# Decoder layer: S5 mixing, cross-attention, feed-forward with butterfly-factored weights

A Trainium2 kernel in raw Bass, and a series of changes to it. Each change is traced through the code, then its result is given.

The kernel is written per engine: SP issues the DMAs, and PE, ACT, DVE and Pool each run their own program, ordered only by counting semaphores. The first phase, `s5_loop`, walks over the groups of 512 tokens; PE transposes and multiplies, ACT and DVE split each operand into a high and a low part for `split3`, and Pool, ACT and DVE meanwhile apply butterfly stages to the 16 columns of `xu` and `yd`. A fold phase then turns those columns into the up and down weights, which leave through `fold` to DRAM. After it `attn_loop` runs cross-attention over PSUM banks numbered by slots, and a feed-forward phase with `Gelu` ends the layer. Shared SBUF buffers and PSUM banks are handed from one engine to the next by waits such as `fold_pe`, `up_add` and `yd_loaded`.

## The inputs

The reference program's inputs, by name, type and shape:

~~~text
x: float32 [4, 2048, 512]
ctx_1024: float32 [4, 77, 512]
L0_attn_log_dt: float32 [64]
L0_attn_log_Lambda_real: float32 [64]
L0_attn_Lambda_imag: float32 [64]
L0_attn_V: complex64 [64, 64]
L0_attn_Vinv: complex64 [64, 64]
L0_xattn_Wq: float32 [512, 512]
L0_xattn_Wk: float32 [512, 512]
L0_xattn_Wv: float32 [512, 512]
L0_xattn_Wo: float32 [512, 512]
L0_ffn_W_exp: float32 [512, 2048]
L0_ffn_b_exp: float32 [2048]
L0_ffn_up_weights: float32 [11, 1024, 2, 2]
L0_ffn_up_bias: float32 [2048]
L0_ffn_down_weights: float32 [11, 1024, 2, 2]
L0_ffn_W_con: float32 [2048, 512]
L0_ffn_b_con: float32 [512]
L0_ffn_down_bias: float32 [512]
~~~

## The kernel

This version passes the check below. Parts that the changes do not touch are left out, as marked.

~~~python
import concourse.bass as bass
from concourse import mybir
from contextlib import ExitStack
import math
def decoder_layer(nc, x, ctxT, log_dt, log_re, lam_im, vt, vinv, wqT, wkT, wvT, woT, wexpT, bexp, upbias,
                  lo_up, lo_dn, hi_up, hi_dn, wcon, bcon, dbias, ident_in, out):
    F32, F32R, I32 = mybir.dt.float32, mybir.dt.float32r, mybir.dt.int32
    ALU = mybir.AluOpType
    ACT = mybir.ActivationFunctionType
    AX = mybir.AxisListType
    P = 128
    NB, S, D = x.shape
    HS = vt.shape[0]
    L = ctxT.shape[2] // x.shape[0]
    HID = wexpT.shape[0]
    NH = 16
    HD = D // NH
    KC = D // P
    HPC = P // HD
    CK = HPC * L
    KP = (CK + 2) // 3
    CKP = 3 * KP
    NJ = KC * 3
    V_AT = [0, 2 * HD, 5 * HD, 9 * HD]
    MC = HID // P
    LOS = 7
    HIS = 4
    LOW = lo_up.shape[1]
    GT = 512
    FOLD = 16
    T = GT // P
    NG = NB * S // GT
    GB = S // GT
    XW = D + 1
    XP = D + 2
    EPS = 1e-5
    SCALE = 1.0 / math.sqrt(HD)
    MAGIC = 1.5 * 2.0 ** 23
    C1, C2 = 6.28125, 0.001934051513671875
    C3 = 2 * math.pi - C1 - C2
    PI_CLAMP = 3.1415925
    LN2_HI, LN2_LO = 0.693145751953125, 1.428606765330187e-06
    EXP_SERIES = [1.0 / math.factorial(k) for k in range(7, 0, -1)]
    EXP_MAX = 87.0
    x_g = x.rearrange("t (g p) d -> g p t d", p=P)
    x1_d = nc.dram_tensor("x1_scratch", [NB * S, D], F32).ap()
    x2_d = nc.dram_tensor("x2_scratch", [NB * S, D], F32).ap()
# ... lines 48 to 51 left out
    kt_d = nc.dram_tensor("kt_scratch", [2, P, KC, NB * L], F32).ap()
    v_d = nc.dram_tensor("v_scratch", [2, L, NB, D], F32).ap()
    wu_d = nc.dram_tensor("wu_scratch", [MC, P, D], F32).ap()
    wd_d = nc.dram_tensor("wd_scratch", [MC, P, D], F32).ap()
# ... lines 56 to 59 left out
        def __init__(self, at):
            self.at = at
        def put(self, name, shape, dt):
            size = 4 * math.prod(shape[1:])
            t = nc.alloc_sbuf_tensor_at(name, shape, dt, offset=self.at)
            self.at += -(-size // 32) * 32
            return t
# ... lines 67 to 189 left out
    with ExitStack() as ctx:
        def sem(name):
            return ctx.enter_context(nc.semaphore(name))
        ps = ctx.enter_context(nc.psum_tensor("ps", [P, 8, 512], F32))
        s5_loaded, ident_loaded, kctx_loaded, wv_loaded = (
            sem(n) for n in ("s5_loaded", "ident_loaded", "kctx_loaded", "wv_loaded"))
        lo_loaded = [sem("lo_up_loaded"), sem("lo_dn_loaded")]
        xu_loaded = [sem(f"xu_loaded{q}") for q in range(4)]
        bias_loaded, hiw_loaded, yd_loaded = sem("bias_loaded"), sem("hiw_loaded"), sem("yd_loaded")
        s5_act, s5_dve, s5_pe = sem("s5_act"), sem("s5_dve"), sem("s5_pe")
        r_zero, r_hi, r_lo = sem("r_zero"), sem("r_hi"), sem("r_lo")
        kv_pe, kv_hi, kv_lo = sem("kv_pe"), sem("kv_hi"), sem("kv_lo")
        kt_stored, v_stored = sem("kt_stored"), sem("v_stored")
        lo_step, tup_ready, tdn_ready = sem("lo_step"), sem("tup_ready"), sem("tdn_ready")
        xu_pe, bup_pe, bup_back = sem("xu_pe"), sem("bup_pe"), sem("bup_back")
        xu_back = [sem("xu_back_act"), sem("xu_back_dve")]
        x_loaded, x1_stored = sem("x_loaded"), sem("x1_stored")
        ln_step, ln_var, ln_pow, ln_ready = sem("ln_step"), sem("ln_var"), sem("ln_pow"), sem("ln_ready")
        half_ready, xn1_ready = sem("half_ready"), sem("xn1_ready")
# ... lines 209 to 232 left out
        LN_STEPS = 4
        P_SLOT = {2: 0, 3: 4, 0: 14, 1: 21}
        O_SLOT = {2: 3, 3: 7, 0: 18, 1: 20}
        X_SLOT = (9, 11, 17, 19)
        V_SLOT = (8, 10, 12, 13)
        Q_SLOT = 24
        SLOT_GROUP = [-1] * 3 + [-2] + [-1] * 3 + [-2] + [-1, 1, -1, 1, -1, -1] + [0] * 3 + [1, -1, 1, -1] + [0] * 3 + [1] * 4
        SLOTS, HI_SLOTS = 28, 24
        hi_slot = lambda n: n - sum(o < n for o in O_SLOT.values())
        STEPS = MC + KC
        def after(eng, s, n):
            if not (isinstance(n, int) and n == 0):
                eng.wait_ge(s, n)
        class Link:
            def __init__(self, eng, s, n=0):
                self.eng, self.s, self.n = eng, s, n
            def __call__(self, ins, meanwhile=None):
                self.n = self.n + 1
                ins.then_inc(self.s, 1)
                if meanwhile:
                    meanwhile()
                self.eng.wait_ge(self.s, self.n)
        class Slots:
            def __init__(self, s, per):
                self.s, self.per, self.last = s, per, per - 1
            def start(self):
                self.last -= self.per
            def done(self, ins, n):
                ins.then_inc(self.s, n - self.last)
                self.last = n
        def attn_loop(eng, body):
            inside = lambda g: lambda d: 0 <= g + d < NG
            for g in (0, 1):
                body(g, inside(g))
            with eng.Fori(2, NG - 2) as g:
                body(g, lambda d: True)
            for g in range(NG - 2, NG + 2):
                body(g, inside(g))
# ... lines 271 to 279 left out
        def split3(pe, bank, parts, first=True, last=True):
            n = 3 * len(parts)
            i = 0
            for ah, al, bh, bl in parts:
                for a, b in ((ah, bh), (ah, bl), (al, bh)):
                    mm = pe.matmul(bank, a, b, start=first and i == 0, stop=last and i == n - 1)
                    i += 1
            return mm
        def pair(m, i, d):
            if m == 0:
                return 4 * i + 2 * d, 4 * i + 2 * d + 1, 2 * i + d
            if m == 1:
                return 4 * i + d, 4 * i + d + 2, 2 * i + d
            if m == 2:
                return i + 8 * d, i + 8 * d + 4, i + 4 * d
            return i + 4 * d, i + 4 * d + 8, i + 4 * d
        def s5_loop(eng, body, between=lambda m: None):
            for m in range(HIS):
                between(m)
                if m == 0:
                    body(0, 0, 0, True, True)
                with eng.Fori(1 if m == 0 else 0, GB if m < HIS - 1 else GB - 2) as i:
                    body(GB * m + i, m, i, True, True)
            body(NG - 2, HIS - 1, GB - 2, True, False)
            body(NG - 1, HIS - 1, GB - 1, False, False)
        def stored(sp, s, g):
            sp.wait_ge(s, (g + 1) * 16)
        block = ctx.enter_context(nc.Block())
        @block.sync
        def _(sp):
# ... lines 310 to 315 left out
            sp.dma_start(wv[:, :, :], rows(wvT)).then_inc(wv_loaded, 16)
            sp.dma_start(wgu[:, :], lo_up).then_inc(lo_loaded[0], 16)
            wexp_v = wexpT.rearrange("(c p) n -> p c n", p=P)
            for q in range(4):
                sp.dma_start(xu[:, 4 * q:4 * q + 4, 0:D], wexp_v[:, 4 * q:4 * q + 4, :]).then_inc(xu_loaded[q], 16)
                if q == 0:
                    sp.dma_start(xa[:, 0, :, :], x_g[0]).then_inc(x_loaded, 16)
            sp.dma_start(be[:, :], bexp).then_inc(bias_loaded, 16)
            sp.dma_start(ub[:, :], upbias).then_inc(bias_loaded, 16)
            sp.dma_start(ident[:, :], ident_in).then_inc(ident_loaded, 16)
            sp.dma_start(hiw[:, 0, :, :, :], hi_up).then_inc(hiw_loaded, 16)
            sp.dma_start(hiw[:, 1, :, :, :], hi_dn).then_inc(hiw_loaded, 16)
            yd_v = wcon.rearrange("(c p) n -> p c n", p=P)
            def load_yd(q):
                sp.dma_start(yd[:, 4 * q:4 * q + 4, :], yd_v[:, 4 * q:4 * q + 4, :]).then_inc(yd_loaded, 16)
            def load_x(g):
                sp.wait_ge(x_loaded, 16 * g)
                sp.dma_start(xa[:, g, :, :], x_g[g]).then_inc(x_loaded, 16)
            sp.wait_ge(kv_lo, KC)
            sp.dma_start(kt_d[0], raw(kth[:, :, :])).then_inc(kt_stored, 16)
            sp.dma_start(kt_d[1], raw(ktl[:, :, :])).then_inc(kt_stored, 16)
            load_yd(0)
            sp.wait_ge(kt_stored, 32)
            load_x(1)
            load_yd(1)
            sp.wait_ge(kv_lo, KC + NB)
            sp.dma_start(v_d[0], raw(vsh[:, :, :])).then_inc(v_stored, 16)
            sp.dma_start(v_d[1], raw(vsl[:, :, :])).then_inc(v_stored, 16)
            load_yd(2)
            sp.wait_ge(v_stored, 32)
            load_x(2)
            load_yd(3)
            load_x(3)
            sp.dma_start(wgd[:, :], lo_dn).then_inc(lo_loaded[1], 16)
            def s5_store(g):
                sp.wait_ge(x1_ready, KC * g + KC)
                sp.dma_start(x1_st[g], xa[:, g % 4, :, :]).then_inc(x1_stored, 16)
                stored(sp, x1_stored, g)
            with sp.Fori(0, NG - 4) as g:
                s5_store(g)
                sp.wait_ge(x_loaded, (g + 4) * 16)
                sp.dma_start(xa[:, g % 4, :, :], x_g[g + 4]).then_inc(x_loaded, 16)
            for g in range(NG - 4, NG):
                s5_store(g)
# ... lines 360 to 363 left out
            sp.dma_start(wq_raw[:, :, :], rows(wqT)).then_inc(wq_loaded, 16)
            def store_fold(half, d):
                for j in range(4):
                    for out in fold_out:
                        sp.wait_ge(out, 8 * half + 2 * j + 2)
                    four = slice(4 * j, 4 * j + 4)
                    sp.dma_start(d[four].rearrange("m p n -> p m n"), fold[:, four, :]).then_inc(fold_stored[j], 16)
            def load_k(b):
                for hl, t in ((0, kh), (1, kl)):
                    for h in range(HPC):
                        sp.dma_start(raw(t[h * HD:(h + 1) * HD, b % 2, :, h * L:(h + 1) * L]),
                                     kt_d[hl, h * HD:(h + 1) * HD, :, b * L:(b + 1) * L]).then_inc(k_loaded, 16)
            def load_v(b):
                for hl, t in ((0, vh), (1, vl)):
                    for h, r, n, c, at in pieces:
                        to = V_AT[c] + h * HD
                        src = v_d[hl, r:r + n, b, :].rearrange("k (f n) -> k f n", f=KC)
                        sp.dma_start(raw(t[at:at + n, :, to:to + HD]),
                                     src[:, :, h * HD:(h + 1) * HD]).then_inc(v_loaded, 16)
            def load_x1(g):
                sp.wait_ge(x1_loaded, g * 16)
                sp.dma_start(x1[:, g % 4, :, :], x1_ld[g]).then_inc(x1_loaded, 16)
            store_fold(0, wu_d)
            load_x1(2)
            sp.wait_ge(k_zero, 1)
            load_k(0)
            store_fold(1, wd_d)
            sp.wait_ge(v_zero, 1)
            load_v(0)
            sp.dma_start(wo_raw[:, :, :], rows(woT)).then_inc(wo_loaded, 16)
            sp.wait_ge(k_loaded, 16 * 2 * HPC)
            load_k(1)
            load_x1(3)
            def store_x2(g):
                sp.wait_ge(dve_slot, SLOTS * g + O_SLOT[3] + 1)
                sp.dma_start(x2_g[g - 2], x1[:, (g + 2) % 4, :, :]).then_inc(x2_stored, 16)
                sp.wait_ge(x2_stored, (g - 1) * 16)
            def turn(g):
                sp.wait_ge(x1_loaded, g * 16 + 32)
                store_x2(g)
                sp.dma_start(x1[:, (g + 2) % 4, :, :], x1_ld[g + 2]).then_inc(x1_loaded, 16)
# ... lines 405 to 421 left out
            for j in range(4):
                sp.wait_ge(fold_stored[j], 16 * 2)
            def load_w(ms):
                for m in ms:
                    for t, d in ((wu_raw, wu_d), (wd_raw, wd_d)):
                        sp.dma_start(t[m][:, :], d[m]).then_inc(w_loaded[m], 16)
# ... lines 428 to 444 left out
            def store_out(g):
                sp.wait_ge(out_ready, T * g + T)
                sp.dma_start(out_g[g], x2[:, g % 2, :, :]).then_inc(out_stored, 16)
                stored(sp, out_stored, g)
# ... lines 449 to 455 left out
        def _(pool):
            nc.gpsimd.memset(rh[:, :, :].bitcast(F32), 0.0)
            nc.gpsimd.memset(rl[:, :, :].bitcast(F32), 0.0).then_inc(r_zero, 1)
            link = Link(pool, lo_step)
            def paths(w, up, loaded, ready, stages=range(1, LOS)):
                pool.wait_ge(loaded, 16)
                for s in stages:
                    n = 2 ** s
# ... lines 464 to 473 left out
                    else:
                        ins.then_inc(ready, 1)
            paths(wgu, True, lo_loaded[0], tup_ready)
            nc.gpsimd.memset(mhalf[:, :], -0.5).then_inc(half_ready, 1)
            def rsqrt(n, read, count):
                after(pool, read, count)
                pool.wait_ge(half_ready, 1)
                pool.wait_ge(ln_var, n + 1)
                nc.gpsimd.tensor_tensor(rstd[:, :], var_e[:, :], mhalf[:, :], ALU.pow).then_inc(ln_pow, 1)
                pool.wait_ge(ln_pow, n + 1)
                nc.gpsimd.tensor_tensor(nmr[:, :], nmean[:, :], rstd[:, :], ALU.mult).then_inc(ln_ready, 1)
            rsqrt(0, xn1_ready, 0)
            rsqrt(1, xn1_ready, T)
            pool.wait_ge(yd_loaded, 16 * 4)
            def body(g, m, i, more, ahead):
                md = HIS - 1 - m
                after(pool, dn_b, 2 * g)
                after(pool, dn_a, 2 * g)
                pool.wait_ge(hiw_loaded, 32)
                for d in range(2):
                    ca, cb, q = pair(md, i, d)
                    nc.gpsimd.tensor_tensor(td[:, d, 1, :], yd[:, cb, :],
                                            hiw[:, 1, md, q, 2:3].broadcast_to([P, D]), ALU.mult).then_inc(dn_p, 1)
                pool.wait_ge(dn_p, 2 * g + 2)
                pool.wait_ge(dn_q, 2 * g + 2)
                if ahead:
                    rsqrt(g + 2, xn1_ready, T * (g + 2))
                for d in range(2):
                    ca, cb, q = pair(md, i, d)
                    nc.gpsimd.tensor_tensor(yd[:, ca, :], td[:, d, 0, :], td[:, d, 1, :], ALU.add).then_inc(dn_a, 1)
                for d in range(2 if more else 1):
                    ca, cb, q = pair(m, i, d)
                    for o, c in ((0, ca), (1, cb)):
                        pool.wait_ge(up_mul, 8 * g + 4 * d + 4)
                        pool.wait_ge(bup_back, 1)
                        nc.gpsimd.tensor_tensor(xu[:, c, 0:XW], tu[:, d, 2 * o, 0:XW], tu[:, d, 2 * o + 1, 0:XW],
                                                ALU.add).then_inc(up_add, 1)
            def down_paths(m):
                if m:
                    stages = {1: range(1, LOS - 2), 2: [LOS - 2], 3: [LOS - 1]}[m]
                    paths(wgd, False, lo_loaded[1], tdn_ready, stages)
            s5_loop(pool, body, down_paths)
            rsqrt(NG, xn1_ready, T * NG)
            pool.wait_ge(fold_pe, MC)
            pool.wait_ge(upb_ready, 1)
            nc.gpsimd.memset(kh[:, :, :, :].bitcast(F32), 0.0)
            nc.gpsimd.memset(kl[:, :, :, :].bitcast(F32), 0.0).then_inc(k_zero, 1)
            pool.wait_ge(fold_pe, 2 * MC)
            nc.gpsimd.memset(vh[:, :, :].bitcast(F32), 0.0)
            nc.gpsimd.memset(vl[:, :, :].bitcast(F32), 0.0)
            for e in es:
                z = nc.gpsimd.memset(e[:, :, CK:CKP], 0.0)
            z.then_inc(v_zero, 1)
            pool.wait_ge(v_zero, 1)
            def norm(g, has):
                if not has(0):
                    return
                if has(1):
                    rsqrt(NG + 1 + g, xn2_ready, g + 1)
                for t in range(T):
                    pool.wait_ge(rinv_ready, T * g + t + 1)
                    e = es[t % 2][:, :, 0:CK].rearrange("p f (h k) -> p f h k", k=L)
                    r = rinv[:, t % 2, :].rearrange("p (f h) -> p f h", f=KC)
                    for f in range(KC):
                        mul = nc.gpsimd.tensor_tensor(e[:, f], e[:, f], r[:, f].unsqueeze(2).broadcast_to([P, HPC, L]), ALU.mult)
                    mul.then_inc(p_ready, 1)
            attn_loop(pool, norm)
            rsqrt(2 * NG, xn2_ready, NG)
            pool.wait_ge(ob_loaded, 32)
            nc.gpsimd.tensor_tensor(ob[:, :], ob[:, :], ob2[:, :], ALU.add).then_inc(ob_ready, 1)
            pool.wait_ge(ob_ready, 1)
            def bias(g, more):
                pool.wait_ge(xn3_ready, g + 1)
                for t in range(T):
                    add = nc.gpsimd.tensor_tensor(x2[:, g % 2, t, :], x2[:, g % 2, t, :], ob[:, :], ALU.add)
                add.then_inc(x2b_ready, 1)
                if more:
                    rsqrt(2 * NG + 1 + g, xn3_ready, g + 1)
# ... lines 552 to 555 left out
        def _(act):
            A = nc.scalar.activation
# ... lines 558 to 561 left out
            def apply_tile(xs, xn, t):
                return A(xn[:, t, :], xs[:, t, :], ACT.Identity, bias=nmr[:, t:t + 1], scale=rstd[:, t:t + 1])
            def apply(xs, xn, ready):
                for t in range(T):
                    ins = apply_tile(xs, xn, t)
                ins.then_inc(ready, 1)
            def apply1(g):
                act.wait_ge(ln_ready, g + 1)
                after(act, t1_done, KC * g)
                for t in range(T):
                    apply_tile(xa[:, g % 4], xn1, t).then_inc(xn1_ready, 1)
            def hi1_piece(g, c):
                act.wait_ge(t1_done, KC * g + c + 1)
                A(xt1h[:, g % 2, c, :], ps[:, c, :], ACT.Copy).then_inc(hi1_done, 1)
            def hi1(g):
                for c in range(KC):
                    hi1_piece(g, c)
            for f in range(KC):
                act.wait_ge(kv_pe, f + 1)
                A(kth[:, f, :], ps[:, 4 + f, 0:NB * L], ACT.Copy).then_inc(kv_hi, 1)
            act.wait_ge(r_zero, 1)
            for k in range(NB):
                act.wait_ge(s5_pe, k + 1)
# ... lines 585 to 591 left out
                    apply1(0)
                act.wait_ge(kv_pe, KC + k + 1)
                A(vsh[:, k, :], ps[0:L, 4 + k, :], ACT.Copy).then_inc(kv_hi, 1)
            for c in range(0, MC, 2):
                act.wait_ge(xu_pe, c + 1)
                A(xu[:, c, 0:D], ps[:, 4 + c % 4, :], ACT.Copy).then_inc(xu_back[0], 1)
                n = c // 2 - (MC // 2 - 1 - KC)
                if 0 <= n < KC:
                    hi1_piece(0, n)
            apply1(1)
            act.wait_ge(v_stored, 32)
            act.wait_ge(hiw_loaded, 32)
            act.wait_ge(xu_back[1], MC // 2)
            act.wait_ge(bup_back, 1)
            def body(g, m, i, more, ahead):
                if more:
                    after(act, s5_done, KC * g)
                    hi1(g + 1)
                for d in range(2):
                    after(act, up_add, 4 * g)
                    ca, cb, q = pair(m, i, d)
                    for o in range(2):
                        A(tu[:, d, 2 * o, 0:XW], xu[:, ca, 0:XW], ACT.Copy, scale=hiw[:, 0, m, q, 2 * o:2 * o + 1]).then_inc(up_mul, 1)
                        A(tu[:, d, 2 * o + 1, 0:XW], xu[:, cb, 0:XW], ACT.Copy, scale=hiw[:, 0, m, q, 2 * o + 1:2 * o + 2]).then_inc(up_mul, 1)
                if ahead:
                    apply1(g + 2)
            s5_loop(act, body)
            act.wait_ge(up_add, 4 * NG)
            act.wait_ge(dn_a, 2 * NG)
            act.wait_ge(dn_b, 2 * NG)
            def fold_piece(n):
                act.wait_ge(fold_pe, n + 1)
                if n >= FOLD:
                    act.wait_ge(fold_stored[n % FOLD // 4], 16)
                A(fold[:, n % FOLD, :], ps[:, n % 8, :], ACT.Copy).then_inc(fold_out[0], 1)
            def apply2(g):
                act.wait_ge(ln_ready, NG + g + 1)
                apply(x1[:, g % 4], xn2, xn2_ready)
            for n in range(0, MC, 2):
                fold_piece(n)
                if n == 6:
                    apply2(0)
            for c in range(KC):
                act.wait_ge(pre_pe, c + 1)
                A(xt2h[:, c, :], ps[:, 4 + c, :], ACT.Copy).then_inc(pre_hi, 1)
            act.wait_ge(wq_loaded, 16)
            A(wqh[:, :, :], wq_raw[:, :, :], ACT.Copy).then_inc(wq_hi, 1)
            for n in range(MC, 2 * MC, 2):
                fold_piece(n)
            for c in range(KC):
                act.wait_ge(pre_pe, KC + c + 1)
                A(qh[:, c, :], ps[:, 4 + c, :], ACT.Copy).then_inc(pre_hi, 1)
            for j in range(4):
                act.wait_ge(fold_stored[j], 16 * 2)
            def apply3(g):
                act.wait_ge(ln_ready, 2 * NG + g + 1)
                apply(x2[:, g % 2], xn3, xn3_ready)
            def split_w(m):
                act.wait_ge(w_loaded[m], 32)
                A(wuh[m][:, :], wu_raw[m][:, :], ACT.Copy).then_inc(w_hi, 1)
                A(wdh[m][:, :], wd_raw[m][:, :], ACT.Copy).then_inc(w_hi, 1)
            his = Slots(act_hi, HI_SLOTS)
            def attn_act(g, has):
                his.start()
                if isinstance(g, int) and g == NG + 1:
                    for c in range(KC):
                        act.wait_ge(pre3_pe, c + 1)
                        A(xt3h[:, 0, c, :], ps[:, c, :], ACT.Copy).then_inc(pre3_hi, 1)
                    split_w(2)
                    split_w(3)
                def hi(out, n):
                    act.wait_ge(pe_slot, SLOTS * g + n + 1)
                    bank = ps[:, 4 + n % 4, :]
                    if len(out.shape) == 3:
                        bank = bank[0:KP].rearrange("p (j n) -> p j n", j=4)
                    his.done(A(out, bank, ACT.Copy), hi_slot(n))
                def hi_p(t, d):
                    if has(d):
                        for q in range(3):
                            hi(pth[:, 4 * q:4 * q + 4, t * P:(t + 1) * P], P_SLOT[t] + q)
                def hi_x(c):
                    if has(1):
                        hi(xt2h[:, c, :], X_SLOT[c])
                def hi_v(f):
                    if has(-1):
                        hi(aoh[:, f, :], V_SLOT[f])
                def hi_q(o):
                    if has(1):
                        hi(qh[:, o, :], Q_SLOT + o)
                def exp(t):
                    if has(0):
                        act.wait_ge(e_ready, T * g + t + 1)
                        e = es[t % 2][:, :, 0:CK]
                        A(e, e, ACT.Exp, scale=SCALE).then_inc(exp_done, 1)
# ... lines 686 to 714 left out
            def up_hi(g, k, n_gelu, m):
                bank = ps[:, 4 + (k + 2) % 4, :]
                act.wait_ge(pe_step, STEPS * g + k + 3)
                A(bank, bank, ACT.Gelu, bias=up_b[:, m:m + 1]).then_inc(act_gelu, 1)
                act.wait_ge(act_gelu, MC * g + n_gelu + 3)
                A(gth[:, m % 4, :], bank, ACT.Copy).then_inc(act_step, 1)
# ... lines 721 to 743 left out
        def _(dve):
            V = nc.vector
# ... lines 746 to 787 left out
            setup_steps = link.n
            def spread(xs, tiles):
                for t in tiles:
                    ins = V.bn_stats(st[:, t, :], xs[:, t, :])
                return ins
            def moments(n, others=(None,) * 4):
                link = Link(dve, ln_step, setup_steps + LN_STEPS * n + 1)
                if others[0]:
                    others[0]()
                dve.wait_ge(ln_step, setup_steps + LN_STEPS * n + 1)
                after(dve, ln_ready, n)
                V.tensor_tensor(msum[:, :], st[:, :, 1], st[:, :, 4], ALU.add)
                V.tensor_tensor(nsq[:, :], st[:, :, 1], st[:, :, 4], ALU.subtract)
                link(V.tensor_tensor(sq[:, :], st[:, :, 2], st[:, :, 5], ALU.add), others[1])
                V.tensor_scalar(nmean[:, :], msum[:, :], -0.5, None, ALU.mult)
                link(V.tensor_tensor(nsq[:, :], nsq[:, :], nsq[:, :], ALU.mult), others[2])
                link(V.scalar_tensor_tensor(sq[:, :], nsq[:, :], D / 4, sq[:, :], ALU.mult, ALU.add), others[3])
                V.tensor_scalar(var_e[:, :], sq[:, :], 1.0 / D, EPS, ALU.mult, ALU.add).then_inc(ln_var, 1)
            def stats(n, xs, *others):
                spread(xs, range(T)).then_inc(ln_step, 1)
                moments(n, *others)
            def stats1(g, *others):
                dve.wait_ge(x_loaded, 16 * g + 16)
                stats(g, xa[:, g % 4], *others)
            sub = lambda o, a, b: V.tensor_tensor(o, a, b.bitcast(F32), ALU.subtract)
            for f in range(KC):
                dve.wait_ge(kv_hi, f + 1)
                sub(ktl[:, f, :], ps[:, 4 + f, 0:NB * L], kth[:, f, :]).then_inc(kv_lo, 1)
            for k in range(NB):
                dve.wait_ge(s5_pe, k + 1)
# ... lines 818 to 820 left out
                dve.wait_ge(kv_hi, KC + k + 1)
                sub(vsl[:, k, :], ps[0:L, 4 + k, :], vsh[:, k, :]).then_inc(kv_lo, 1)
                if k == 1:
                    stats1(0)
            for k in range(NB):
                dve.wait_ge(r_hi, k + 1)
                for h in range(2):
                    half = slice(h * HS, (h + 1) * HS)
                    lo = V.scalar_tensor_tensor(rl[half, k, half], ps[half, k, 0:HS], 2.0,
                                                rh[half, k, half].bitcast(F32), ALU.mult, ALU.subtract)
                lo.then_inc(r_lo, 1)
            def lo1_piece(g, c):
                dve.wait_ge(hi1_done, KC * g + c + 1)
                sub(xt1l[:, g % 2, c, :], ps[:, c, :], xt1h[:, g % 2, c, :]).then_inc(lo1_done, 1)
            def lo1(g):
                for c in range(KC):
                    lo1_piece(g, c)
            for c in range(1, MC, 2):
                dve.wait_ge(xu_pe, c + 1)
                V.tensor_copy(xu[:, c, 0:D], ps[:, 4 + c % 4, :]).then_inc(xu_back[1], 1)
                n = c // 2
                if n == 2:
                    dve.wait_ge(x_loaded, 16 * 2)
                if 2 <= n < 2 + T:
                    ins = spread(xa[:, 1], [n - 2])
                if n == 1 + T:
                    ins.then_inc(ln_step, 1)
                if n == 2 + T:
                    moments(1)
                if n >= MC // 2 - KC:
                    lo1_piece(0, n - (MC // 2 - KC))
            dve.wait_ge(bup_pe, 1)
            V.tensor_copy(xu[:, :, D], ps[:, 4, 0:MC]).then_inc(bup_back, 1)
            dve.wait_ge(hiw_loaded, 32)
            dve.wait_ge(yd_loaded, 16 * 4)
            def body(g, m, i, more, ahead):
                md = HIS - 1 - m
                def product(d, r):
                    ca, cb, q = pair(md, i, d)
                    mul = V.tensor_scalar(td[:, d, 2 * r, :], yd[:, ca, :], hiw[:, 1, md, q, r:r + 1], None, ALU.mult)
                    if r == 1:
                        mul.then_inc(dn_q, 1)
                products = [lambda d=d, r=r: product(d, r) for d in range(2) for r in range(2)]
                after(dve, dn_a, 2 * g)
                after(dve, dn_b, 2 * g)
                if ahead:
                    stats1(g + 2, products)
                else:
                    for p in products:
                        p()
                for d in range(2):
                    ca, cb, q = pair(md, i, d)
                    dve.wait_ge(dn_p, 2 * g + d + 1)
                    dve.wait_ge(dn_q, 2 * g + d + 1)
                    V.scalar_tensor_tensor(yd[:, cb, :], yd[:, cb, :], hiw[:, 1, md, q, 3:4], td[:, d, 2, :],
                                           ALU.mult, ALU.add).then_inc(dn_b, 1)
                if more:
                    lo1(g + 1)
                for c in range(KC):
                    dve.wait_ge(s5_done, KC * g + c + 1)
                    xs = xa[:, g % 4, :, c * P:(c + 1) * P]
                    V.tensor_tensor(xs, xs, ps[:, 4 + c, :].rearrange("p (t n) -> p t n", t=T), ALU.add).then_inc(x1_ready, 1)
            s5_loop(dve, body)
            ca, cb, q = pair(HIS - 1, GB - 1, 1)
            dve.wait_ge(up_mul, 8 * NG)
            dve.wait_ge(bup_back, 1)
            for o, c in ((0, ca), (1, cb)):
                V.tensor_tensor(xu[:, c, 0:XW], tu[:, 1, 2 * o, 0:XW], tu[:, 1, 2 * o + 1, 0:XW], ALU.add).then_inc(up_add, 1)
            def spread2(g, tiles):
                if tiles[0] == 0:
                    dve.wait_ge(x1_loaded, 16 * g + 16)
                ins = spread(x1[:, g % 4], tiles)
                if tiles[-1] == T - 1:
                    ins.then_inc(ln_step, 1)
            def moments2(g):
                moments(NG + g)
            spread2(0, range(T))
            moments2(0)
            dve.wait_ge(up_add, 4 * NG)
            V.tensor_tensor(up_b[:, :], xu[:, :, D], ub[:, :], ALU.add).then_inc(upb_ready, 1)
            dve.wait_ge(dn_a, 2 * NG)
            def fold_piece(n):
                dve.wait_ge(fold_pe, n + 1)
                if n >= FOLD:
                    dve.wait_ge(fold_stored[n % FOLD // 4], 16)
                V.tensor_copy(fold[:, n % FOLD, :], ps[:, n % 8, :]).then_inc(fold_out[1], 1)
            for n in range(1, MC, 2):
                fold_piece(n)
            for c in range(KC):
                dve.wait_ge(pre_hi, c + 1)
                sub(xt2l[:, c, :], ps[:, 4 + c, :], xt2h[:, c, :]).then_inc(pre_lo, 1)
            dve.wait_ge(wq_hi, 1)
            sub(wql[:, :, :], wq_raw[:, :, :], wqh[:, :, :]).then_inc(wq_lo, 1)
            for n in range(MC + 1, 2 * MC, 2):
                fold_piece(n)
            spread2(1, range(T))
            for c in range(KC):
                dve.wait_ge(pre_hi, KC + c + 1)
                sub(ql[:, c, :], ps[:, 4 + c, :], qh[:, c, :]).then_inc(pre_lo, 1)
            for j in range(4):
                dve.wait_ge(fold_stored[j], 16 * 2)
            def stats3(g):
                dve.wait_ge(x2_loaded, 16 * g + 16)
                stats(2 * NG + g, x2[:, g % 2])
            def split_w(m):
                for i, (hi, lo, whole) in enumerate(((wuh, wul, wu_raw), (wdh, wdl, wd_raw))):
                    dve.wait_ge(w_hi, 2 * m + i + 1)
                    sub(lo[m][:, :], whole[m][:, :], hi[m][:, :]).then_inc(w_lo, 1)
            los = Slots(dve_slot, SLOTS)
            def attn_dve(g, has):
                los.start()
                def lo(out, hi, n):
                    dve.wait_ge(act_hi, HI_SLOTS * g + hi_slot(n) + 1)
                    bank = ps[:, 4 + n % 4, :]
                    if len(out.shape) == 3:
                        bank = bank[0:KP].rearrange("p (j n) -> p j n", j=4)
                    los.done(sub(out, bank, hi), n)
                def lo_p(t, d):
                    if has(d):
                        for q in range(3):
                            part = lambda w: w[:, 4 * q:4 * q + 4, t * P:(t + 1) * P]
                            lo(part(ptl), part(pth), P_SLOT[t] + q)
                def lo_x(c):
                    if has(1):
                        lo(xt2l[:, c, :], xt2h[:, c, :], X_SLOT[c])
                def lo_v(f):
                    if has(-1):
                        lo(aol[:, f, :], aoh[:, f, :], V_SLOT[f])
                def lo_q(o):
                    if has(1):
                        lo(ql[:, o, :], qh[:, o, :], Q_SLOT + o)
                def residual(t, d):
                    if has(d):
                        dve.wait_ge(pe_slot, SLOTS * g + O_SLOT[t] + 1)
                        xs = x1[:, (g + d + 4) % 4, t, :]
                        los.done(V.tensor_tensor(xs, xs, ps[:, 4 + O_SLOT[t] % 4, :], ALU.add), O_SLOT[t])
# ... lines 957 to 1026 left out
            def up_lo(g, k, m):
                dve.wait_ge(act_step, STEPS * g + k + 3)
                sub(gtl[:, m % 4, :], ps[:, 4 + (k + 2) % 4, :], gth[:, m % 4, :]).then_inc(dve_step, 1)
# ... lines 1030 to 1058 left out
        def _(pe):
            def two(bank, a, b, c, d):
                pe.matmul(bank, a, b, start=True, stop=False)
                return pe.matmul(bank, c, d, start=False, stop=True)
# ... lines 1063 to 1069 left out
            U = (flat(ur2), flat(ui2), flat(un2))
# ... lines 1071 to 1088 left out
            def t1(g):
                for t in range(T):
                    pe.wait_ge(xn1_ready, T * g + t + 1)
                    for c in range(KC):
# ... lines 1093 to 1095 left out
                        if t == T - 1:
                            mm.then_inc(t1_done, 1)
            pe.wait_ge(tup_ready, 1)
            for c in range(MC):
                if c % 4 == 0:
                    pe.wait_ge(xu_loaded[c // 4], 16)
                if c < 4:
                    pe.wait_ge(kv_lo, KC + c + 1)
                else:
                    pe.wait_ge(xu_back[c % 2], (c - 4) // 2 + 1)
                if c == 4:
                    pe.wait_ge(ident_loaded, 16)
                    pe.wait_ge(r_lo, NB)
                    t1(0)
                pe.matmul(ps[:, 4 + c % 4, :], tup[:, c * P:(c + 1) * P], xu[:, c, 0:D], start=True, stop=True).then_inc(xu_pe, 1)
            pe.wait_ge(bias_loaded, 32)
            pe.wait_ge(xu_back[0], (MC - 4) // 2 + 1)
            for c in range(MC):
                mm = pe.matmul(ps[:, 4, c:c + 1], tup[:, c * P:(c + 1) * P], be[:, c:c + 1], start=True, stop=True)
            mm.then_inc(bup_pe, 1)
            pe.wait_ge(bup_back, 1)
            for half in xu_back:
                pe.wait_ge(half, MC // 2)
            def body(g, s, more):
                if more:
                    t1(g + 1)
                after(pe, x1_ready, KC * g)
                for c in range(KC):
                    pe.wait_ge(lo1_done, KC * g + c + 1)
                    for j in range(NB):
                        sl = slice(j * P, (j + 1) * P)
                        r_h = rh[:, 0:NB - j, :].rearrange("p k n -> p (k n)")
                        r_l = rl[:, 0:NB - j, :].rearrange("p k n -> p (k n)")
                        mm = split3(pe, ps[:, 4 + c, j * P:NB * P], [(xt1h[:, s, c, sl], xt1l[:, s, c, sl], r_h, r_l)],
                                    first=(j == 0), last=(j == NB - 1))
                    mm.then_inc(s5_done, 1)
            body(0, 0, True)
            body(1, 1, True)
            with pe.Fori(1, NG // 2 - 1) as h:
                body(2 * h, 0, True)
                body(2 * h + 1, 1, True)
            body(NG - 2, 0, True)
            body(NG - 1, 1, False)
            pe.wait_ge(up_add, 4 * NG)
            pe.wait_ge(x1_ready, KC * NG)
            def turn2(bank, c):
                for t in range(T):
                    mm = pe.transpose(bank[:, t * P:(t + 1) * P], xn2[:, t, c * P:(c + 1) * P], ident[:, :])
                return mm
            def query(bank, o):
                cols = slice(o * P, (o + 1) * P)
                return split3(pe, bank, [(wqh[:, k, cols], wql[:, k, cols], xt2h[:, k, :], xt2l[:, k, :]) for k in range(KC)])
            def fold_bank(n):
                if n >= 8:
                    pe.wait_ge(fold_out[n % 2], (n - 8) // 2 + 1)
                return ps[:, n % 8, :]
            for n in range(MC):
                bank = fold_bank(n)
                for k in range(KC):
                    mm = pe.transpose(bank[:, k * P:(k + 1) * P], xu[:, n, k * P:(k + 1) * P], ident[:, :])
                mm.then_inc(fold_pe, 1)
            for out in fold_out:
                pe.wait_ge(out, MC // 2)
            pe.wait_ge(xn2_ready, 1)
            for k in range(KC):
                turn2(ps[:, 4 + k, :], k).then_inc(pre_pe, 1)
            pe.wait_ge(dn_a, 2 * NG)
            pe.wait_ge(dn_b, 2 * NG)
            pe.wait_ge(tdn_ready, 1)
            for n in range(MC, 2 * MC):
                c = n - MC
                if c == 4:
                    pe.wait_ge(pre_lo, KC)
                pe.matmul(fold_bank(n), tdn[:, c * P:(c + 1) * P], yd[:, c, :], start=True, stop=True).then_inc(fold_pe, 1)
            for out in fold_out:
                pe.wait_ge(out, MC)
            pe.wait_ge(wq_lo, 1)
            for o in range(KC):
                query(ps[:, 4 + o, :], o).then_inc(pre_pe, 1)
            def turn3(bank, c):
                for t in range(T):
                    mm = pe.transpose(bank[:, t * P:(t + 1) * P], xn3[:, t, c * P:(c + 1) * P], ident[:, :])
                return mm
            slots = Slots(pe_slot, SLOTS)
            def attn_pe(g, has):
                slots.start()
                def bank(n):
                    last = SLOTS * g + n - 4
                    if isinstance(g, int):
                        while last >= 0 and not 0 <= last // SLOTS + SLOT_GROUP[last % SLOTS] < NG:
                            last -= 4
                        last = max(last, -1)
                    after(pe, dve_slot, last + 1)
                    return ps[:, 4 + n % 4, :]
                def scores(t):
                    if not has(0):
                        return
                    if t == 0:
                        if isinstance(g, int) and g == 0:
                            pe.wait_ge(pre_lo, 2 * KC)
                        else:
                            pe.wait_ge(dve_slot, SLOTS * g)
                        pe.wait_ge(k_loaded, (g // GB + 1) * 16 * 2 * HPC)
                    after(pe, e_ready, T * g + t)
                    tok = slice(t * P, (t + 1) * P)
                    b = (g // GB) % 2
                    for f in range(KC):
                        mm = split3(pe, ps[:, f, 0:CK], [(qh[:, f, tok], ql[:, f, tok], kh[:, b, f, :], kl[:, b, f, :])])
                    mm.then_inc(s_done, 1)
                def turn_p(t, d):
                    if not has(d):
# ... lines 1207 to 1214 left out
                def turn_x(c):
                    if not has(1):
                        return
                    if c == 0:
                        pe.wait_ge(xn2_ready, g + 2)
                    slots.done(turn2(bank(X_SLOT[c]), c), X_SLOT[c])
# ... lines 1221 to 1272 left out
            def up(bank, m, s, first):
                if first:
                    pe.wait_ge(w_lo, 2 * m + 1)
                return split3(pe, bank, [(wuh[m][:, k * P:(k + 1) * P], wul[m][:, k * P:(k + 1) * P], xt3h[:, s, k, :], xt3l[:, s, k, :])
                                         for k in range(KC)])
# ... lines 1278 to 1285 left out
                def bank():
                    pe.wait_ge(dve_step, STEPS * g + max(k - 1, 1))
                    return ps[:, 4 + (k + 2) % 4, :]
# ... lines 1289 to 1332 left out
def kernel(**inputs):
# ... lines 1334 to 1370 left out
    for name, a in arrays.items():
        feed[f"in_{name}"] = a
        aps.append(nc.dram_tensor(f"in_{name}", a.shape, mybir.dt.from_np(a.dtype), kind="ExternalInput").ap())
    out = nc.dram_tensor("out_x", arrays["x"].shape, mybir.dt.float32, kind="ExternalOutput").ap()
# ... lines 1375 to 1378 left out
~~~

## The check

Each version is built for the chip and then run in the instruction-level simulator with its race detector on. The run must end, and the outputs must be finite and agree with the reference within bounds. A version can fail by a data race (a PSUM bank conflict among them), a semaphore race, a deadlock, NaN or inf, wrong values, a read of memory that it has not written, or a refusal by the build. The simulator fills memory that was never written with NaN and refuses most reads of bytes that still belong to an earlier tile.

## Change 1, to the kernel above

~~~diff
--- before.py
+++ after.py
@@ -484,8 +484,8 @@
                 nc.gpsimd.tensor_tensor(nmr[:, :], nmean[:, :], rstd[:, :], ALU.mult).then_inc(ln_ready, 1)
             rsqrt(0, xn1_ready, 0)
             rsqrt(1, xn1_ready, T)
-            pool.wait_ge(yd_loaded, 16 * 4)
-            def body(g, m, i, more, ahead):
+            pool.wait_ge(yd_loaded, 16)
+            def body(g, m, i, _more, ahead):
                 md = HIS - 1 - m
                 after(pool, dn_b, 2 * g)
                 after(pool, dn_a, 2 * g)
@@ -501,7 +501,7 @@
                 for d in range(2):
                     ca, cb, q = pair(md, i, d)
                     nc.gpsimd.tensor_tensor(yd[:, ca, :], td[:, d, 0, :], td[:, d, 1, :], ALU.add).then_inc(dn_a, 1)
-                for d in range(2 if more else 1):
+                for d in range(2):
                     ca, cb, q = pair(m, i, d)
                     for o, c in ((0, ca), (1, cb)):
                         pool.wait_ge(up_mul, 8 * g + 4 * d + 4)
~~~

The change lowers Pool's `yd_loaded` wait from `16 * 4` to `16`, and makes Pool's `body` form both `xu` pairs in every iteration, ignoring `more`. Two things are to be checked: whether the `yd` columns that Pool's first products read have landed once `yd_loaded` reaches 16, and whether the last pair's `xu` columns and their `up_add` increments come from one engine only.

The four `load_yd(q)` calls each bring four of the 16 `yd` columns and add 16 to `yd_loaded`. Pool's first call has `m` 0, so `md` is 3, and `pair(3, 0, 0)` returns columns 0 and 8. Its first product reads `yd[:, cb, :]`, column 8, which `load_yd(2)` brings, the third load. The other waits in front of it give no cover: `ln_var` at 2 rests on DVE's `x_loaded` wait of 32, hence on `load_x(1)`, which SP issues before `load_yd(2)`, and the `hiw` DMAs are issued before any `yd` load. DVE's own wait for 64 stands after `moments(1)`. Pool can therefore read column 8 while its DMA is still writing it.

In the last call `i` is 3, and `pair(3, 3, 1)` returns columns 7 and 15. Pool now forms them, and DVE's code after `s5_loop` forms them too, with no order between the two, so `up_add` ends at 66 against the awaited 64. That is a second fault, but it arises in the sixteenth call; the unguarded `yd` read is in the first.

Verdict: it fails with a data race.

Result: the version failed with a data race.

~~~text
RaceCondition: Single-core race (core 0)
READ(yd_70) without proper synchronization with prior op WRITE(yd_70) that updates yd_loaded to 48, but this READ only waited on yd_loaded >= 16. The prior op is SDMA packets on HWDGE queue of SP (qSPDynamicHW) engines 0,1,2,3,4,5,6,7,8,9,10,11,12,13,14,15 (#26 on engine 0).
Prior Instruction I-263 :  SP DMACopy out=[dt.float32@yd_70_set+4096:[[8192, 128], [512, 4], [1, 512]]] in=[dt.float32@in_wcon_set+524288:[[512, 128], [65536, 4], [1, 512]]] queue=qSPDynamicHW mode=Copy oob_is_err=True cce_op=AluOpType.bypass single_packet=False ant_dge_precooked=True  update:S[yd_loaded]+=16
[cut]
~~~

## Change 2, to the kernel above

~~~diff
--- before.py
+++ after.py
@@ -829,30 +829,19 @@
                     lo = V.scalar_tensor_tensor(rl[half, k, half], ps[half, k, 0:HS], 2.0,
                                                 rh[half, k, half].bitcast(F32), ALU.mult, ALU.subtract)
                 lo.then_inc(r_lo, 1)
-            def lo1_piece(g, c):
-                dve.wait_ge(hi1_done, KC * g + c + 1)
-                sub(xt1l[:, g % 2, c, :], ps[:, c, :], xt1h[:, g % 2, c, :]).then_inc(lo1_done, 1)
             def lo1(g):
                 for c in range(KC):
-                    lo1_piece(g, c)
+                    dve.wait_ge(hi1_done, KC * g + c + 1)
+                    sub(xt1l[:, g % 2, c, :], ps[:, c, :], xt1h[:, g % 2, c, :]).then_inc(lo1_done, 1)
             for c in range(1, MC, 2):
                 dve.wait_ge(xu_pe, c + 1)
                 V.tensor_copy(xu[:, c, 0:D], ps[:, 4 + c % 4, :]).then_inc(xu_back[1], 1)
-                n = c // 2
-                if n == 2:
-                    dve.wait_ge(x_loaded, 16 * 2)
-                if 2 <= n < 2 + T:
-                    ins = spread(xa[:, 1], [n - 2])
-                if n == 1 + T:
-                    ins.then_inc(ln_step, 1)
-                if n == 2 + T:
-                    moments(1)
-                if n >= MC // 2 - KC:
-                    lo1_piece(0, n - (MC // 2 - KC))
+            stats1(1)
             dve.wait_ge(bup_pe, 1)
             V.tensor_copy(xu[:, :, D], ps[:, 4, 0:MC]).then_inc(bup_back, 1)
+            lo1(0)
             dve.wait_ge(hiw_loaded, 32)
-            dve.wait_ge(yd_loaded, 16 * 4)
+            dve.wait_ge(yd_loaded, 16)
             def body(g, m, i, more, ahead):
                 md = HIS - 1 - m
                 def product(d, r):
~~~

The change moves DVE's `stats1(1)` and `lo1(0)` out of the loop over `xu` columns to run after it, and lowers DVE's `yd_loaded` wait from `16 * 4` to `16`. Two things are to be checked: whether the later `ln_var` and `lo1_done` increments leave no engine in a circular wait, and whether the `yd` columns read by the first `product` calls have landed when `yd_loaded` reaches 16.

`stats1(1)` waits for `x_loaded` 32 and `ln_ready` 1, after 16 `xu_pe` increments. PE's `xu` matmuls wait for `xu_loaded`, `kv_lo` and `xu_back`, and before column 4 for `r_lo` and the `xn1_ready` of `apply1(0)`. ACT's loop waits for `xu_pe` and the `t1_done` of `t1(0)`. None of these stands behind `ln_var` 2 or `lo1_done`, so the loop drains, `bup_pe` follows, and `lo1(0)` finds four `hi1_done` increments. Pool's `rsqrt(1, xn1_ready, T)`, ACT's `apply1(1)` and PE's `t1(1)` then follow in turn. `lo1(0)` behind `stats1(1)` is also the order inside `body`, where `lo1(g + 1)` comes after `stats1(g + 2)`, so `t1` meets no new order.

The first `product` calls read `yd` columns 0 and 4, from `load_yd(0)` and `load_yd(1)`; a count of 16 alone does not cover column 4. They run inside `stats1(2, products)`, which opens with `x_loaded` 48. That means `load_x(2)` is complete, and SP issued it after both loads. All three span 128 partitions, hence 16 engines, and the Trainium skill's page "DMA: Bandwidth & Descriptors" states that an engine's increment lands only after its every earlier write. Columns 8 and 12 wait for `dn_p`, which Pool raises behind its own `yd_loaded` 64.

Verdict: it passes the check.

Result: the version passed the check.

## Change 3, to the kernel above

This one passes the check and is taken as given; later changes start from it.

~~~diff
--- before.py
+++ after.py
@@ -28,6 +28,7 @@
     LOW = lo_up.shape[1]
     GT = 512
     FOLD = 16
+    IN_WGU = LOW // D
     T = GT // P
     NG = NB * S // GT
     GB = S // GT
@@ -383,14 +384,15 @@
             def load_x1(g):
                 sp.wait_ge(x1_loaded, g * 16)
                 sp.dma_start(x1[:, g % 4, :, :], x1_ld[g]).then_inc(x1_loaded, 16)
-            store_fold(0, wu_d)
+            store_fold(0, wd_d)
             load_x1(2)
-            sp.wait_ge(k_zero, 1)
-            load_k(0)
-            store_fold(1, wd_d)
             sp.wait_ge(v_zero, 1)
             load_v(0)
             sp.dma_start(wo_raw[:, :, :], rows(woT)).then_inc(wo_loaded, 16)
+            store_fold(1, wu_d)
+            sp.wait_ge(k_zero, 1)
+            load_k(0)
+            sp.wait_ge(k_zero, 2)
             sp.wait_ge(k_loaded, 16 * 2 * HPC)
             load_k(1)
             load_x1(3)
@@ -515,15 +517,16 @@
             s5_loop(pool, body, down_paths)
             rsqrt(NG, xn1_ready, T * NG)
             pool.wait_ge(fold_pe, MC)
-            pool.wait_ge(upb_ready, 1)
-            nc.gpsimd.memset(kh[:, :, :, :].bitcast(F32), 0.0)
-            nc.gpsimd.memset(kl[:, :, :, :].bitcast(F32), 0.0).then_inc(k_zero, 1)
-            pool.wait_ge(fold_pe, 2 * MC)
             nc.gpsimd.memset(vh[:, :, :].bitcast(F32), 0.0)
             nc.gpsimd.memset(vl[:, :, :].bitcast(F32), 0.0)
             for e in es:
                 z = nc.gpsimd.memset(e[:, :, CK:CKP], 0.0)
             z.then_inc(v_zero, 1)
+            pool.wait_ge(fold_pe, 2 * MC)
+            pool.wait_ge(upb_ready, 1)
+            for b in range(2):
+                nc.gpsimd.memset(kh[:, b].bitcast(F32), 0.0)
+                nc.gpsimd.memset(kl[:, b].bitcast(F32), 0.0).then_inc(k_zero, 1)
             pool.wait_ge(v_zero, 1)
             def norm(g, has):
                 if not has(0):
@@ -616,9 +619,6 @@
                 if ahead:
                     apply1(g + 2)
             s5_loop(act, body)
-            act.wait_ge(up_add, 4 * NG)
-            act.wait_ge(dn_a, 2 * NG)
-            act.wait_ge(dn_b, 2 * NG)
             def fold_piece(n):
                 act.wait_ge(fold_pe, n + 1)
                 if n >= FOLD:
@@ -628,9 +628,12 @@
                 act.wait_ge(ln_ready, NG + g + 1)
                 apply(x1[:, g % 4], xn2, xn2_ready)
             for n in range(0, MC, 2):
+                if IN_WGU <= n < IN_WGU + 2:
+                    act.wait_ge(up_add, 4 * NG)
+                    act.wait_ge(dn_a, 2 * NG)
+                    act.wait_ge(dn_b, 2 * NG)
+                    apply2(0)
                 fold_piece(n)
-                if n == 6:
-                    apply2(0)
             for c in range(KC):
                 act.wait_ge(pre_pe, c + 1)
                 A(xt2h[:, c, :], ps[:, 4 + c, :], ACT.Copy).then_inc(pre_hi, 1)
@@ -896,15 +899,16 @@
                 moments(NG + g)
             spread2(0, range(T))
             moments2(0)
-            dve.wait_ge(up_add, 4 * NG)
-            V.tensor_tensor(up_b[:, :], xu[:, :, D], ub[:, :], ALU.add).then_inc(upb_ready, 1)
-            dve.wait_ge(dn_a, 2 * NG)
             def fold_piece(n):
                 dve.wait_ge(fold_pe, n + 1)
                 if n >= FOLD:
                     dve.wait_ge(fold_stored[n % FOLD // 4], 16)
                 V.tensor_copy(fold[:, n % FOLD, :], ps[:, n % 8, :]).then_inc(fold_out[1], 1)
             for n in range(1, MC, 2):
+                if IN_WGU <= n < IN_WGU + 2:
+                    dve.wait_ge(up_add, 4 * NG)
+                    dve.wait_ge(dn_a, 2 * NG)
+                    V.tensor_tensor(up_b[:, :], xu[:, :, D], ub[:, :], ALU.add).then_inc(upb_ready, 1)
                 fold_piece(n)
             for c in range(KC):
                 dve.wait_ge(pre_hi, c + 1)
@@ -1136,8 +1140,6 @@
                 body(2 * h + 1, 1, True)
             body(NG - 2, 0, True)
             body(NG - 1, 1, False)
-            pe.wait_ge(up_add, 4 * NG)
-            pe.wait_ge(x1_ready, KC * NG)
             def turn2(bank, c):
                 for t in range(T):
                     mm = pe.transpose(bank[:, t * P:(t + 1) * P], xn2[:, t, c * P:(c + 1) * P], ident[:, :])
@@ -1149,24 +1151,27 @@
                 if n >= 8:
                     pe.wait_ge(fold_out[n % 2], (n - 8) // 2 + 1)
                 return ps[:, n % 8, :]
+            pe.wait_ge(dn_a, 2 * NG)
+            pe.wait_ge(dn_b, 2 * NG)
+            pe.wait_ge(tdn_ready, 1)
             for n in range(MC):
-                bank = fold_bank(n)
-                for k in range(KC):
-                    mm = pe.transpose(bank[:, k * P:(k + 1) * P], xu[:, n, k * P:(k + 1) * P], ident[:, :])
-                mm.then_inc(fold_pe, 1)
+                if n == 4:
+                    pe.wait_ge(x1_ready, KC * NG)
+                pe.matmul(fold_bank(n), tdn[:, n * P:(n + 1) * P], yd[:, n, :], start=True, stop=True).then_inc(fold_pe, 1)
             for out in fold_out:
                 pe.wait_ge(out, MC // 2)
             pe.wait_ge(xn2_ready, 1)
             for k in range(KC):
                 turn2(ps[:, 4 + k, :], k).then_inc(pre_pe, 1)
-            pe.wait_ge(dn_a, 2 * NG)
-            pe.wait_ge(dn_b, 2 * NG)
-            pe.wait_ge(tdn_ready, 1)
+            pe.wait_ge(up_add, 4 * NG)
             for n in range(MC, 2 * MC):
                 c = n - MC
                 if c == 4:
                     pe.wait_ge(pre_lo, KC)
-                pe.matmul(fold_bank(n), tdn[:, c * P:(c + 1) * P], yd[:, c, :], start=True, stop=True).then_inc(fold_pe, 1)
+                bank = fold_bank(n)
+                for k in range(KC):
+                    mm = pe.transpose(bank[:, k * P:(k + 1) * P], xu[:, c, k * P:(k + 1) * P], ident[:, :])
+                mm.then_inc(fold_pe, 1)
             for out in fold_out:
                 pe.wait_ge(out, MC)
             pe.wait_ge(wq_lo, 1)
~~~

## Change 4, on top of change 3

~~~diff
--- before.py
+++ after.py
@@ -389,10 +389,6 @@
             sp.wait_ge(v_zero, 1)
             load_v(0)
             sp.dma_start(wo_raw[:, :, :], rows(woT)).then_inc(wo_loaded, 16)
-            store_fold(1, wu_d)
-            sp.wait_ge(k_zero, 1)
-            load_k(0)
-            sp.wait_ge(k_zero, 2)
             sp.wait_ge(k_loaded, 16 * 2 * HPC)
             load_k(1)
             load_x1(3)
@@ -517,6 +513,10 @@
             s5_loop(pool, body, down_paths)
             rsqrt(NG, xn1_ready, T * NG)
             pool.wait_ge(fold_pe, MC)
+            pool.wait_ge(upb_ready, 1)
+            nc.gpsimd.memset(kh[:, :, :, :].bitcast(F32), 0.0)
+            nc.gpsimd.memset(kl[:, :, :, :].bitcast(F32), 0.0).then_inc(k_zero, 1)
+            pool.wait_ge(fold_pe, 2 * MC)
             nc.gpsimd.memset(vh[:, :, :].bitcast(F32), 0.0)
             nc.gpsimd.memset(vl[:, :, :].bitcast(F32), 0.0)
             for e in es:
~~~

The change removes `store_fold(1, wu_d)`, `load_k(0)` and two `k_zero` waits from SP, and adds a clear of `kh` and `kl` and a `fold_pe` wait on Pool before the `vh` clear. Two things are to be checked: whether the memory of `kh` and `kl` is dead once `fold_pe` reaches `MC`, and whether DMAs issued before SP's `k_loaded` wait raise it to `16 * 2 * HPC`.

In the version it starts from, fold pieces 0 to 15 multiply `tdn` by `yd`, and pieces 16 to 31 transpose `xu` against `ident`. Pool there clears `kh` and `kl` behind `fold_pe` 32 and `upb_ready`. `turn3` reads `ident` again later, and `upb_ready` marks DVE's read of `xu[:, :, D]`, so what these waits protect is `xu`, whose bytes the clears reuse. The added clear of `kh` waits for `fold_pe` 16, not 32, and for `upb_ready`. DVE raises `upb_ready` among its first eight pieces, so that wait is met before piece 16. PE's waits after piece 15, those among the transposes included, are `fold_out`, `xn2_ready`, `up_add` and `pre_lo`; none orders the transposes against the clear, which can zero `xu` columns still to be read.

`load_k` raises `k_loaded`. `load_k(0)` is deleted and `load_k(1)` stands behind the wait, so the count is 0 against 16 * 2 * 4 = 128 and SP parks. This second fault comes later: pieces 16 to 23 need `fold_out` counts of at most 8 and no further DMA, so PE reads `xu` before every engine has stopped.

Verdict: it fails with a data race.

Result: the version failed with a data race.

~~~text
RaceCondition: Single-core race (core 0)
READ(xu_69) without proper synchronization with prior op WRITE(kh_114) which is Pool instruction #181, but this READ is only synchronized with Pool instructions through #180.
Prior Instruction I-1276 :  PL Memset wait:S[upb_ready]>=1 out=[dt.float32@kh_114_set:[[2464, 128], [1, 2464]]] mode=Const constant=0 
Current Instruction I-6422 :  PE Matmult out=[dt.float32@ps_set+2944:[[4096, 128], [1, 128]]] in=[dt.float32@ident_49_set:[[128, 128], [1, 128]], dt.float32@xu_69_set+2954:[[8224, 128], [1, 128]]] start_tensor_calc=True stop_tensor_calc=True is_transpose=True tile_size=(128, 128) tile_position=(0, 0)  update:S[fold_pe]++1
~~~
